# Four-layer graph neural network with sum and max aggregation over edges

A Trainium2 kernel in raw Bass, and a series of changes to it. Each change is traced through the code, then its result is given.

The engines run separate programs ordered by named semaphores. During setup SP loads the edge lists, DVE packs them into keys, Pool gathers windows of keys, and PE multiplies one-hot rows into blocks of adjacency counts. ACT copies each block into a staging slot and SP stores it to DRAM; `cells_ready`, `cells_copied`, `block_stored` and `stage_free` pass the buffers along. `ok_i` records whether every count and window fitted: if so, sum passes multiply the stored blocks with the node features, and otherwise they gather a row for each edge, as the max passes do. `edge_buf` holds `msg`, `run` and `ea` for the edge passes and `parts` for the dense passes.

## The inputs

The reference program's inputs, by name, type and shape:

~~~text
x: float32 [6250, 96]
src: int32 [200000]
dst: int32 [200000]
edge_attr_32: float32 [200000, 32]
L0_gnn_W1_l: float32 [96, 96]
L0_gnn_b1: float32 [96]
L0_gnn_W1_r: float32 [96, 96]
L0_gnn_W2_l: float32 [96, 96]
L0_gnn_b2: float32 [96]
L0_gnn_W2_r: float32 [96, 96]
L1_gnn_W_self: float32 [96, 96]
L1_gnn_W_neigh: float32 [96, 96]
L1_gnn_b: float32 [96]
L2_gnn_W1_msg: float32 [96, 96]
L2_gnn_W1_edge: float32 [32, 96]
L2_gnn_W1_root: float32 [96, 96]
L2_gnn_b1: float32 [96]
L2_gnn_W2_msg: float32 [96, 96]
L2_gnn_W2_edge: float32 [32, 96]
L2_gnn_W2_root: float32 [96, 96]
L2_gnn_b2: float32 [96]
L3_gnn_W1: float32 [96, 96]
L3_gnn_b1: float32 [96]
L3_gnn_W2: float32 [96, 96]
L3_gnn_b2: float32 [96]
L3_gnn_gn1_w: float32 [96]
L3_gnn_gn1_b: float32 [96]
L3_gnn_gn1_a: float32 [96]
L3_gnn_gn2_w: float32 [96]
L3_gnn_gn2_b: float32 [96]
L3_gnn_gn2_a: float32 [96]
~~~

## The kernel

This version passes the check below. Parts that the changes do not touch are left out, as marked.

~~~python
from contextlib import ExitStack
import concourse.bass as bass
from concourse import mybir
P = 128
N, E, D, DE = 6250, 200000, 96, 32
TILES = -(-N // P)
NPAD = TILES * P
GROUP = 7
GROUPS = TILES // GROUP
HALF = 16
STEP = 2 * HALF
STEPS = -(-E // (P * STEP))
SLOTS = STEPS * STEP
TAIL = E - (P - 1) * SLOTS
MAIN, REST = 112, 15
QUAD = P // DE
BIG = 3.4028235e38
PAD_NODE = 8191
SRC_BITS = 13
WIN = 8
WINDOWS = NPAD // WIN
ROW = 32
ROWS = P * SLOTS // ROW
WIN_TILES = 3
WIN_ROWS = WIN_TILES * P // ROW
WIN_GROUP = 112
WIN_GROUPS = WINDOWS // WIN_GROUP
WIN_BLOCKS = TILES // WIN_GROUPS
QUARTER = 4
HOT_ROWS = QUARTER * WIN_TILES
CELLS = WIN * TILES
MAX_COUNT = 16.0
A_BUFS = 4
PARTS = 3
EPS = 1e-5
WEIGHTS = ["L0_gnn_W1_l", "L0_gnn_W1_r", "L0_gnn_W2_l", "L0_gnn_W2_r", "L1_gnn_W_self",
           "L1_gnn_W_neigh", "L2_gnn_W1_msg", "L2_gnn_W1_root", "L2_gnn_W2_msg",
           "L2_gnn_W2_root", "L3_gnn_W1", "L3_gnn_W2"]
BIASES = {"L0_gnn_W1_l": "L0_gnn_b1", "L0_gnn_W2_l": "L0_gnn_b2", "L1_gnn_W_self": "L1_gnn_b",
          "L2_gnn_W1_root": "L2_gnn_b1", "L2_gnn_W2_root": "L2_gnn_b2",
          "L3_gnn_W1": "L3_gnn_b1", "L3_gnn_W2": "L3_gnn_b2"}
NORMS = ["L3_gnn_gn1_w", "L3_gnn_gn1_b", "L3_gnn_gn1_a", "L3_gnn_gn2_w", "L3_gnn_gn2_b",
         "L3_gnn_gn2_a"]
STAGES = [
# ... lines 45 to 68 left out
def numbered():
    seen = {}
    for i, s in enumerate(STAGES):
        yield i, seen.get(s[0], 0), s
        seen[s[0]] = seen.get(s[0], 0) + 1
PASSES = [s for s in STAGES if s[0] == "edges"]
LOADS = 2 + len(WEIGHTS) + len(BIASES) + 2 * QUAD + len(NORMS)
class Chain:
    def __init__(self, engine, sem):
        self.engine, self.sem, self.n, self.reg, self.per = engine, sem, 0, None, 0
    def __call__(self, ins):
        self.n += 1
        ins.then_inc(self.sem, 1)
        self.engine.wait_ge(self.sem, self.n if self.reg is None else self.reg * self.per + self.n)
    def enter(self, reg, per, first=0):
        self.reg, self.per, self.at, self.first = reg, per, self.n, first
        self.n -= first * per
    def leave(self, trips):
        assert self.n == self.at + self.per - self.first * self.per
        self.n, self.reg = self.at + self.per * trips, None
def place(k):
    how = PASSES[k][2]
    return how, sum(s[2] == how for s in PASSES[:k])
def build(nc, a, out):
    f32, bf16, i32, f8 = mybir.dt.float32, mybir.dt.bfloat16, mybir.dt.int32, mybir.dt.float8e4
    ALU = mybir.AluOpType
    ACT = mybir.ActivationFunctionType
    AX = mybir.AxisListType
    with ExitStack() as ctx:
        def sb(name, shape, dt=f32):
            return ctx.enter_context(nc.sbuf_tensor(name, shape, dt))
        def sem(name):
            return ctx.enter_context(nc.semaphore(name))
        table = nc.dram_tensor("table", (NPAD, D), f32, kind="Internal").ap()
        running = nc.dram_tensor("running", (P * SLOTS, D), f32, kind="Internal").ap()
        keys = nc.dram_tensor("keys", (ROWS, ROW), i32, kind="Internal").ap()
        sample_rows = nc.dram_tensor("sample_rows", (P, SLOTS // ROW), f32, kind="Internal").ap()
        starts = nc.dram_tensor("starts", (NPAD + 1,), f32, kind="Internal").ap()
        adjacency = nc.dram_tensor("adjacency", (TILES, P, TILES * P // 2), bf16, kind="Internal").ap()
        edge_tail = nc.dram_tensor("edge_tail", (SLOTS, DE), f32, kind="Internal").ap()
# ... lines 109 to 112 left out
        tmp = sb("tmp_sb", [P, TILES, D])
        node_tile = {"x": x, "h": h, "h2": h2, "agg": agg, "agg2": tmp}
        src = sb("src_sb", [P, SLOTS + STEP], i32)
        dst_f = sb("dst_f", [P, SLOTS])
        keep = sb("keep", [P, SLOTS])
        idx_stage = sb("idx_stage", [P, 2, HALF], i32)
        keep_stage = sb("keep_stage", [P, 2, HALF])
        edge_buf = sb("edge_buf", [P, 2 * HALF * (2 * D + DE)])
        msg = edge_buf[:, 0:2 * HALF * D].rearrange("p (b s f) -> p b s f", b=2, f=D)
        run = edge_buf[:, 2 * HALF * D:4 * HALF * D].rearrange("p (b s f) -> p b s f", b=2, f=D)
        ea = edge_buf[:, 4 * HALF * D:].rearrange("p (b s f) -> p b s f", b=2, f=DE)
        parts = edge_buf[:, 0:TILES * PARTS * D // 2].bitcast(bf16).rearrange("p (t k f) -> p t k f", k=PARTS, f=D)
        a_buf = sb("a_buf", [P, A_BUFS, TILES, P], f8)
        part_sum = sb("part_sum", [P, 2, D])
        eaT = sb("eaT", [P, 2, HALF // QUAD, P])
        fix_row = sb("fix_row", [P, D])
        fixed = sb("fixed", [P, D])
        chainT = sb("chainT", [D, P + 1])
        ident = sb("ident", [P, P])
        ones = sb("ones", [P, P])
        over = sb("over", [P, 4 * TILES])
        neg_max = sb("neg_max", [P, 1])
        bad = sb("bad", [P, 2])
        ok_i = sb("ok_i", [P, 1], i32)
        edges_i = sb("edges_i", [1, 1], i32)
        win_i = sb("win_i", [WIN_GROUP, WIN_GROUPS], i32)
        v_w = sb("v_w", [WIN_GROUP, WIN_GROUPS])
        v_n = sb("v_n", [P, TILES])
        node_i = sb("node_i", [P, TILES], i32)
# ... lines 142 to 145 left out
        idx_w = sb("idx_w", [WIN_GROUP, WIN_GROUPS], i32)
        idx_n = sb("idx_n", [P, TILES], i32)
        need_w = sb("need_w", [WIN_GROUP, WIN_GROUPS])
        base_w = sb("base_w", [WIN_GROUP, WIN_GROUPS])
        ramp = sb("ramp", [WIN_GROUP, WIN_GROUPS, WIN_ROWS], i32)
        ramp_f = sb("ramp_f", [WIN_GROUP, WIN_GROUPS, WIN_ROWS])
        rows_w = sb("rows_w", [WIN_GROUP, WIN_GROUPS, WIN_ROWS], i32)
        cols = sb("cols", [P, 2, HOT_ROWS * P // (WIN * QUARTER), 2], mybir.dt.int16)
        start_n = sb("start_n", [P, TILES])
        iota_c = sb("iota_c", [P, CELLS], mybir.dt.int16)
        def inside(tile, at, shape, dt):
            n = 1
            for v in shape[1:]:
                n *= v
            size = {f32: 4, i32: 4, bf16: 2, f8: 1}[dt]
            assert at * 4 + n * size <= TILES * D * 4 and n * size % 4 == 0
            v = tile[:, :, :].rearrange("p t f -> p (t f)")[0:shape[0], at:at + n * size // 4]
            v = v if dt == f32 else v.bitcast(dt)
            names = "abcd"[:len(shape) - 1]
            if len(names) == 1:
                return v
            return v.rearrange(f"p ({' '.join(names)}) -> p {' '.join(names)}",
                               **{c: m for c, m in zip(names, shape[1:])})
        part_i = inside(agg, 0, [P, SLOTS], i32)
        key_i = inside(h2, 0, [P, SLOTS], i32)
        near_w = inside(agg, SLOTS, [WIN_GROUP, WIN_GROUPS, P], f32)
        samples_w = inside(agg, SLOTS + WIN_GROUPS * P, [WIN_GROUP, WIN_GROUPS, SLOTS // ROW], f32)
        keys_w = inside(agg, 2 * SLOTS, [WIN_GROUP, WIN_GROUPS, ROW], i32)
        near_n = inside(tmp, SLOTS, [P, TILES, P], bf16)
        samples_n = inside(x, 0, [P, TILES, SLOTS // ROW], f32)
        keys_n = inside(x, TILES * TILES, [P, TILES, ROW], i32)
        a_stage = inside(h, 0, [P, TILES, P], f8)
        win_keys = inside(h, SLOTS, [WIN_GROUP, 2, WIN_TILES * P], i32)
        win_tmp = inside(h, SLOTS + 2 * WIN_TILES * P, [WIN_GROUP, 2, WIN_TILES * P], i32)
        decoded = inside(h, SLOTS + 4 * WIN_TILES * P, [WIN_GROUP, 2, 2, WIN_TILES * P], f32)
        colsT = inside(h2, 0, [P, 2, WINDOWS // QUARTER, WIN_TILES, QUARTER], f32)
        cell_hot = inside(tmp, 0, [P, 2, HOT_ROWS, CELLS], bf16)
        low_hot = inside(agg, 0, [P, 2, HOT_ROWS, P], bf16)
        junk = inside(agg, HOT_ROWS * P, [P, 2, QUARTER * CELLS], f32)
        count = sb("count", [P, TILES])
        end_i = sb("end_i", [P, TILES], i32)
        some = sb("some", [P, TILES])
        mean_scale = sb("mean_scale", [P, TILES])
        stat = sb("stat", [P, 2, TILES])
        prev_i = sb("prev_i", [P, 1], i32)
# ... lines 191 to 204 left out
        ps = ctx.enter_context(nc.psum_tensor("ps", [P, 8, 512], f32))
# ... lines 206 to 290 left out
        EDGE_PARTS = [(0, MAIN), (MAIN, P - 1), (P - 1, P)]
        def by_tile(v):
            return v.rearrange("(t p) f -> p t f", p=P)
# ... lines 294 to 297 left out
        LAST = TILES - 1
        LAST_N = N - LAST * P
        block = ctx.enter_context(nc.Block())
        @block.sync
        def _(sp):
            def load_edges(to, v, done):
                for p0, p1 in EDGE_PARTS:
                    part = v[p0 * SLOTS:min(p1 * SLOTS, E)]
                    w = part.shape[0] // (p1 - p0)
                    sp.dma_start(to[p0:p1, 0:w], part.rearrange("(p s) -> p s", s=w)).then_inc(done, 16)
            def store_running(r, hf, q, n):
                sp.wait_ge(q["scanned"][hf], r + STEPS * n + 2)
                sp.dma_start(running_rows[:, bass.ds(r * (STEP * D) + hf * HALF * D, HALF * D)],
                             run[:, hf, :, :].rearrange("p s f -> p (s f)")).then_inc(q["stored"][hf], 16)
            def load_attributes(r, hf):
                at = bass.ds(r * (STEP * DE) + hf * HALF * DE, HALF * DE)
                for p0, p1 in EDGE_PARTS:
                    v = a["edge_attr_32"][p0 * SLOTS:p1 * SLOTS, :] if p1 < P else edge_tail
                    sp.dma_start(ea[p0:p1, hf, :, :].rearrange("p s f -> p (s f)"),
                                 v.rearrange("(p s) f -> p (s f)", s=SLOTS)[:, at]).then_inc(ea_loaded[hf], 16)
            sp.sem_inc(stage_free, 1)
            sp.wait_ge(zeroed, 1)
            for i, q in enumerate(sets.values()):
                for hf in range(2):
                    sp.dma_start(running_rows[:, (2 * i + hf) * HALF * D:(2 * i + hf + 1) * HALF * D],
                                 run[:, hf, :, :].rearrange("p s f -> p (s f)")).then_inc(q["stored"][hf], 16)
            load_edges(dst_i, a["dst"], dst_loaded)
            with nc.allow_non_contiguous_dma(reason="one word for each partition"):
                sp.dma_start(prev_i[1:P, :], a["dst"][SLOTS - 1:(P - 1) * SLOTS:SLOTS].unsqueeze(1)
                             ).then_inc(dst_loaded, 16)
            load_edges(src, a["src"], src_loaded)
            sp.wait_ge(keys_made, 1)
            sp.dma_start(keys.rearrange("(p r) c -> p (r c)", p=P), key_i).then_inc(keys_stored, 16)
            sp.dma_start(sample_rows, samples[:, :]).then_inc(keys_stored, 16)
            sp.dma_start(edge_tail[0:TAIL, :], a["edge_attr_32"][E - TAIL:E, :]).then_inc(loaded, 16)
            sp.dma_start(edge_tail[TAIL:SLOTS, :].rearrange("(p q) f -> p (q f)", p=64),
                         run[0:64, :, :, :].rearrange("p a s f -> p (a s f)")[:, 0:(SLOTS - TAIL) * DE // 64]
                         ).then_inc(loaded, 16)
            for i, name in enumerate(WEIGHTS):
                sp.dma_start(w_all[0:D, i, :], a[name]).then_inc(loaded, 16)
                if name in BIASES:
                    sp.dma_start(w_all[D:D + 1, i, :], a[BIASES[name]].unsqueeze(0)).then_inc(loaded, 16)
            for i, name in enumerate(("L2_gnn_W1_edge", "L2_gnn_W2_edge")):
                for q in range(QUAD):
                    sp.dma_start(w_edge[q * DE:(q + 1) * DE, i, q, :], a[name]).then_inc(loaded, 16)
            for i, name in enumerate(NORMS):
                sp.dma_start(norm_p[:, i, :], a[name].unsqueeze(0).to_broadcast([P, D])).then_inc(loaded, 16)
            def store_blocks(first, end):
                with sp.Fori(first, end) as r:
                    sp.wait_ge(cells_copied, r * 4 + 4 + 2)
                    sp.sem_inc(marks, 1)
                    sp.dma_start(adjacency[bass.ds(r, 1), :, :].rearrange("a p n -> (a p) n"),
                                 a_stage.rearrange("p t n -> p (t n)").bitcast(bf16)).then_inc(block_stored, 16)
                    sp.wait_ge(block_stored, r * 16 + 16)
                    sp.sem_inc(stage_free, 1)
            store_blocks(0, 6 * WIN_BLOCKS)
            sp.wait_ge(starts_made, 1)
            with nc.allow_non_contiguous_dma(reason="single words: one for each node"):
                sp.dma_start(starts[1:NPAD + 1].rearrange("(t p) -> p t", p=P), find_n[1][:, :]
                             ).then_inc(starts_stored, 16)
                sp.dma_start(starts[0:1].unsqueeze(0), keep[0:1, 0:1]).then_inc(starts_stored, 16)
                sp.wait_ge(starts_stored, 32)
                sp.dma_start(start_n[:, :], starts[0:NPAD].rearrange("(t p) -> p t", p=P)).then_inc(starts_loaded, 16)
            store_blocks(6 * WIN_BLOCKS, TILES)
            sp.wait_ge(ok_ready, 1)
            dense = sp.value_load(ok_i[0:1, 0:1], min_val=0, max_val=1)
            for i, k, stage in numbered():
                if stage[0] != "edges":
                    continue
                how, n = place(k)
                q = sets[how]
                if how == "sum":
                    with sp.If(dense):
                        with sp.Fori(0, GROUPS) as r:
                            for b in range(GROUP):
                                uses = len(range(b % A_BUFS, GROUP, A_BUFS))
                                sp.wait_ge(a_used[b % A_BUFS], r * uses + uses * GROUPS * n + b // A_BUFS + 1)
                                sp.dma_start(a_buf[:, b % A_BUFS, :, :].rearrange("p t n -> p (t n)").bitcast(bf16),
                                             adjacency[bass.ds(r * GROUP + b, 1), :, :].rearrange("a p n -> (a p) n")
                                             ).then_inc(a_loaded[b % A_BUFS], 16)
                    with sp.Else():
                        sp.wait_ge(stage_done, i)
# ... lines 380 to 399 left out
        @block.gpsimd
        def _(pool):
            pool.memset(ident[:, :], 0.0).then_inc(pool_made, 1)
            pool.wait_ge(pool_made, 1)
            pool.affine_select(out=ident[:, :], in_=ident[:, :], compare_op=ALU.not_equal, fill=1.0,
                               base=0, pattern=[[-1, P]], channel_multiplier=1)
            pool.iota(iota_c[:, :], pattern=[[1, CELLS]], base=0, channel_multiplier=0)
            pool.iota(win_i[:, :], pattern=[[WIN_GROUP, WIN_GROUPS]], base=0, channel_multiplier=1)
            pool.iota(ramp[:, :, :], pattern=[[0, WIN_GROUPS], [1, WIN_ROWS]], base=0, channel_multiplier=0)
            pool.iota(node_i[:, :], pattern=[[P, TILES]], base=1, channel_multiplier=1)
            pool.iota(start_i[:, :], pattern=[[0, 1]], base=0, channel_multiplier=SLOTS).then_inc(ready, 1)
            def gather(to, frm, idx, done):
                pool.indirect_dma_start(to, None, frm, bass.IndirectOffsetOnAxis(ap=idx, axis=0)
                                        ).then_inc(done, 16)
            pool.wait_ge(keys_stored, 32)
            for i, (to, frm, idx) in enumerate(((samples_w, sample_rows, idx_w), (keys_w, keys, idx_w))):
                pool.wait_ge(find_ready, i + 1)
                for g in range(WIN_GROUPS):
                    gather(to[:, g, :], frm, idx[:, g:g + 1], found[i])
            pool.wait_ge(rows_ready, 1)
            for g in range(WIN_GROUPS):
                if g >= 2:
                    pool.wait_ge(decoded_ready, g - 1)
                for row in range(WIN_ROWS):
                    gather(win_keys[:, g % 2, row * ROW:(row + 1) * ROW], keys, rows_w[:, g, row:row + 1],
                           win_gathered[g % 2])
            for i, (to, frm) in enumerate(((samples_n, sample_rows), (keys_n, keys))):
                pool.wait_ge(find_ready, i + 3)
                for t in range(TILES):
                    gather(to[:, t, :], frm, idx_n[:, t:t + 1], found[i + 2])
            pool.wait_ge(nodes_found, 1)
            pool.dma_start(x[:, 0:LAST, :], by_tile(a["x"][0:LAST * P, :])).then_inc(x_loaded, 16)
            pool.dma_start(x[0:LAST_N, LAST, :], a["x"][LAST * P:N, :]).then_inc(x_loaded, 16)
            def edge_pass(q, n):
                with pool.Fori(0, STEPS) as r:
                    for hf in range(2):
                        pool.wait_ge(q["table_stored"], 16 * (n + 1))
                        pool.wait_ge(q["idx_ready"][hf], r + (STEPS + 1) * n + 1)
                        pool.wait_ge(q["scanned"][hf], r + STEPS * n + 1)
                        pool.sem_inc(marks, 1)
                        for s in range(HALF):
                            gather(msg[:, hf, s, :], table, idx_stage[:, hf, s:s + 1], q["gathered"][n][hf])
                for hf in range(2):
                    pool.wait_ge(q["stored"][hf], 16 * STEPS * (n + 1) + 16)
                gather(fix_row[:, :], running, first_i[:, :], q["row_gathered"])
                pool.wait_ge(q["row_fixed"], n + 1)
                pool.indirect_dma_start(running, bass.IndirectOffsetOnAxis(ap=first_i[:, :], axis=0),
                                        fixed[:, :], None).then_inc(q["row_stored"], 16)
                pool.wait_ge(q["row_stored"], 16 * (n + 1))
                for t in range(TILES):
                    gather(agg[:, t, :], running, end_i[:, t:t + 1], q["agg_gathered"])
            pool.wait_ge(ok_ready, 1)
            dense = pool.value_load(ok_i[0:1, 0:1], min_val=0, max_val=1)
            for i, k, stage in numbered():
# ... lines 454 to 462 left out
        def _(act):
            for s in (lhs_ready, *eaT_ready):
                act.sem_inc(s, 1)
            act.sem_inc(cells_copied, 2)
            def copy_keys(g):
                act.wait_ge(dec_turned, g + 1)
                at = slice(g * WIN_GROUP // QUARTER, (g + 1) * WIN_GROUP // QUARTER)
                for v in range(2):
                    act.copy(colsT[:, v, at, :, :].rearrange("p q j w -> p j q w"),
                             ps_dec[:, v, :, :].rearrange("p j (q w) -> p j q w", w=QUARTER)
                             ).then_inc(colsT_ready, 1)
            copy_keys(0)
            for g in range(WIN_GROUPS):
                if g + 1 < WIN_GROUPS:
                    copy_keys(g + 1)
                with act.Fori(g * WIN_BLOCKS, (g + 1) * WIN_BLOCKS) as r:
                    act.wait_ge(stage_free, r + 1)
                    for c in range(4):
                        cells = ps_cells[:, c % 2, :, :]
                        act.wait_ge(cells_ready, r * 4 + c + 3)
                        act.activation(junk[:, c % 2, :].rearrange("p (w c) -> p w c", c=CELLS), cells, ACT.Relu,
                                       bias=neg_max[:, :], accum_out=over[:, bass.ds(r * 4 + c, 1)])
                        act.copy(a_stage[:, :, c * 32:(c + 1) * 32].rearrange("p t (w d) -> p w d t", d=WIN),
                                 cells.rearrange("p w (d t) -> p w d t", t=TILES), saturate=False
                                 ).then_inc(cells_copied, 1)
            roots = 0
            for i, k, stage in numbered():
                act.wait_ge(stage_done, i)
                if stage[0] in ("norm", "graphnorm"):
                    roots += 1
                    v = stat[:, 1, :] if stage[0] == "norm" else g_b[:, :]
                    act.wait_ge(std_in, roots)
                    act.activation(v, v, ACT.Sqrt).then_inc(std_out, 1)
                elif stage[0] == "project":
                    n = len(stage[1])
                    with act.Fori(0, GROUPS) as r:
                        act.wait_ge(transposed, r + GROUPS * k + 1)
                        for j, (name, _) in enumerate(stage[1]):
                            last = act.copy(node_stage[:, j, :, :],
                                            node_tile[name][:, bass.ds(r * GROUP, GROUP), :])
                        last.then_inc(staged, 1)
                        act.wait_ge(transposed, r + GROUPS * k + 2)
                        act.wait_ge(projected, r + GROUPS * k + 1)
                        for j in range(n):
                            last = act.copy(nodeT[0:D, j, :, :], ps_nodeT[j])
                        last.then_inc(lhs_ready, 1)
                elif stage[0] == "edges" and stage[2] == "max":
                    m = place(k)[1]
                    with act.Fori(0, STEPS) as r:
                        for hf in range(2):
                            act.wait_ge(ea_turned[hf], r + STEPS * m + 1)
                            act.wait_ge(edge_ready[hf], r + STEPS * m + 1)
                            act.copy(eaT[:, hf, :, :], ps_eaT[hf]).then_inc(eaT_ready[hf], 1)
        @block.tensor
        def _(pe):
# ... lines 518 to 523 left out
            pe.transpose(ps_firsts, firsts[:, :], ident[:, :]).then_inc(firsts_turned, 1)
            pe.wait_ge(wide_ready, 1)
            pe.transpose(ps_lastT, wide[:, :], ident[:, :]).then_inc(wideT_ready, 1)
            def turn_keys(g):
                pe.wait_ge(decoded_ready, g + 1)
                if g:
                    pe.wait_ge(colsT_ready, 2 * g)
                    if g >= 2:
                        pe.wait_ge(cells_copied, 4 * WIN_BLOCKS * (g - 1) + 2)
                else:
                    pe.wait_ge(crossT_copied, 1)
                for v in range(2):
                    for j in range(WIN_TILES):
                        last = pe.transpose(ps_dec[:, v, j, :], decoded[:, g % 2, v, j * P:(j + 1) * P],
                                            ident[0:WIN_GROUP, 0:WIN_GROUP])
                last.then_inc(dec_turned, 1)
            turn_keys(0)
            for g in range(WIN_GROUPS):
                if g + 1 < WIN_GROUPS:
                    turn_keys(g + 1)
                pe.wait_ge(colsT_ready, 2 * min(g + 2, WIN_GROUPS))
                with pe.Fori(g * WIN_BLOCKS, (g + 1) * WIN_BLOCKS) as r:
                    for c in range(4):
                        pe.wait_ge(build_hot, r * 4 + c + 2)
                        pe.wait_ge(cells_copied, r * 4 + c + 1)
                        for w in range(QUARTER):
                            for j in range(WIN_TILES):
                                m = j * QUARTER + w
                                last = pe.matmul(ps_cells[:, c % 2, w, :], low_hot[:, c % 2, m, :],
                                                 cell_hot[:, c % 2, m, :], start=(j == 0), stop=(j == WIN_TILES - 1))
                        last.then_inc(cells_ready, 1)
            pe.wait_ge(bad_ready, 1)
            pe.matmul(ps_bad, ones[:, :], bad[:, 0:1], start=True, stop=True).then_inc(bad_summed, 1)
            pe.wait_ge(ok_ready, 1)
            dense = pe.value_load(ok_i[0:1, 0:1], min_val=0, max_val=1)
            def dense_pass(n):
                pe.wait_ge(parts_ready, n + 1)
                with pe.Fori(0, GROUPS) as r:
                    for b in range(GROUP):
                        buf = b % A_BUFS
                        uses = len(range(buf, GROUP, A_BUFS))
                        pe.wait_ge(a_loaded[buf], r * (16 * uses) + 16 * (uses * GROUPS * n + b // A_BUFS + 1))
                        pe.wait_ge(acc_used, r * GROUP + TILES * n + b + 1)
                        pe.sem_inc(marks, 1)
# ... lines 568 to 572 left out
            def mend(q, n):
                pe.wait_ge(q["scanned"][1], STEPS * (n + 1) + 1)
                pe.transpose(ps_lastT, run[:, 1, HALF - 1, :], ident[:, :]).then_inc(q["lastT_ready"], 1)
                pe.wait_ge(q["chain_ready"], n + 1)
                pe.transpose(ps_carry, chainT[:, 0:P], ident[0:D, 0:D]).then_inc(q["carry_ready"], 1)
# ... lines 578 to 627 left out
        def _(dve):
# ... lines 629 to 635 left out
            def end_stage(ins, i):
                ins.then_inc(stage_done, 1)
                dve.wait_ge(stage_done, i + 1)
            def over_tiles(v):
                return v.unsqueeze(1).to_broadcast([P, TILES, D])
            def over_features(v):
                return v.unsqueeze(2).to_broadcast([P, TILES, D])
            for v, value in ((src, 0), (dst_i, PAD_NODE), (prev_i, -1), (ones, 1.0),
                             (w_edge, 0.0), (w_all[D:D + 1, :, :], 0.0), (nodeT[D:D + 1, :, :, :], 1.0),
                             (chainT[:, 0:1], 0.0), (edge_buf, 0.0), (bad, 0.0), (neg_max, -MAX_COUNT), (keep[:, 0:1], 0.0)):
                last = dve.memset(v if isinstance(v, bass.AP) else v[tuple(slice(None) for _ in v.shape)], value)
            last.then_inc(zeroed, 1)
            dve.wait_ge(zeroed, 1)
            dve.wait_ge(ready, 1)
            dve.wait_ge(dst_loaded, 64)
            chain(dve.tensor_copy(dst_f[:, :], dst_i))
            dve.tensor_copy(firsts[:, :], dst_f[:, 0:1].to_broadcast([P, P])).then_inc(firsts_wide, 1)
            dve.tensor_copy(samples[:, :], dst_f[:, 0:SLOTS:ROW])
            dve.wait_ge(src_loaded, 48)
            chain(dve.tensor_scalar(part_i, dst_i, SRC_BITS, None, ALU.logical_shift_left))
            dve.tensor_tensor(key_i, part_i, src[:, 0:SLOTS], ALU.bitwise_or).then_inc(keys_made, 1)
            def below(near, table_row, v, rows):
                shape = [near.shape[0], near.shape[1], near.shape[2]]
                chain(dve.tensor_tensor(near, table_row, v.unsqueeze(2).to_broadcast(shape), ALU.is_lt))
                chain(dve.tensor_reduce(rows, near, AX.X, ALU.add))
            def find_partition(v, near, find):
                n, g = v.shape[0], v.shape[1]
                below(near, firsts[0:n, :].unsqueeze(1).to_broadcast([n, g, P]), v, find[0][:, :])
                chain(dve.tensor_scalar(find[0][:, :], find[0][:, :], -1.0, 0.0, ALU.add, ALU.max))
            def find_row(v, rows, find, idx):
                below(rows, rows, v, find[1][:, :])
                chain(dve.tensor_scalar(find[1][:, :], find[1][:, :], -1.0, 0.0, ALU.add, ALU.max))
                chain(dve.scalar_tensor_tensor(out=find[0][:, :], in0=find[0][:, :], scalar=float(SLOTS // ROW),
                                               in1=find[1][:, :], op0=ALU.mult, op1=ALU.add))
                dve.tensor_copy(idx[:, :], find[0][:, :]).then_inc(find_ready, 1)
            def count_below(v, rows_i, near, find):
                chain(dve.tensor_scalar(rows_i, rows_i, SRC_BITS, None, ALU.logical_shift_right))
                below(near, rows_i, v, find[1][:, :])
# ... lines 674 to 679 left out
            find_partition(v_n[:, :], near_n, find_n)
            dve.wait_ge(found[0], 16 * WIN_GROUPS)
            find_row(v_w[:, :], samples_w, find_w, idx_w)
            chain(dve.tensor_copy(ramp_f[:, :, :], ramp[:, :, :]))
            chain(dve.tensor_scalar(base_w[:, :], win_i[:, :], -float(CELLS), None, ALU.mult))
            dve.wait_ge(found[1], 16 * WIN_GROUPS)
            count_below(v_w[:, :], keys_w, near_w[:, :, 0:ROW], find_w)
            chain(dve.tensor_scalar(find_w[1][:, :], find_w[1][:, :], float(ROW), None, ALU.is_ge))
# ... lines 688 to 703 left out
            chain(dve.tensor_copy(first_i[:, :], first_f))
            dve.tensor_copy(wide[:, :], cross.to_broadcast([P, D])).then_inc(wide_ready, 1)
            dve.wait_ge(wideT_ready, 1)
            dve.tensor_copy(crossT[:, :], ps_lastT).then_inc(crossT_copied, 1)
            def decode(g):
                par = g % 2
                d, t = win_tmp[:, 0, :], win_tmp[:, 1, :]
                dve.wait_ge(win_gathered[par], 16 * WIN_ROWS * (g // 2 + 1))
                key = win_keys[:, par, :]
                chain(dve.tensor_scalar(d, key, SRC_BITS, None, ALU.logical_shift_right))
                chain(dve.tensor_scalar(t, key, 7, 63, ALU.logical_shift_right, ALU.bitwise_and))
                if g >= 2:
                    dve.wait_ge(dec_turned, g - 1)
                chain(dve.scalar_tensor_tensor(out=decoded[:, par, 0, :], in0=d, scalar=float(TILES), in1=t,
                                               op0=ALU.mult, op1=ALU.add))
                chain(dve.tensor_scalar(decoded[:, par, 0, :], decoded[:, par, 0, :], base_w[:, g:g + 1], None,
                                        ALU.add))
                chain(dve.tensor_scalar(need_w[:, g:g + 1], decoded[:, par, 0, WIN_TILES * P - 1:WIN_TILES * P],
                                        float(CELLS), None, ALU.is_lt))
                chain(dve.tensor_scalar(d, key, P - 1, None, ALU.bitwise_and))
                dve.tensor_copy(decoded[:, par, 1, :], d).then_inc(decoded_ready, 1)
                dve.wait_ge(decoded_ready, g + 1)
            def one_hot(to, v, c):
                n = to.shape[2]
                shape = [P, HOT_ROWS, n // 2, 2]
                return dve.tensor_tensor(
                    to.rearrange("p m (n t) -> p m n t", t=2),
                    iota_c[:, 0:n].rearrange("p (n t) -> p n t", t=2).unsqueeze(1).to_broadcast(shape),
                    cols[:, v, c * HOT_ROWS:(c + 1) * HOT_ROWS, :].unsqueeze(2).to_broadcast(shape), ALU.is_equal)
            decode(0)
            for g in range(WIN_GROUPS):
                if g + 1 < WIN_GROUPS:
                    decode(g + 1)
                dve.wait_ge(colsT_ready, 2 * g + 2)
                with dve.Fori(g * WIN_BLOCKS, (g + 1) * WIN_BLOCKS) as r:
                    chain.enter(r, 1, g * WIN_BLOCKS)
                    dve.wait_ge(build_hot, r * 4 + 1)
                    n = cols.shape[2]
                    chain(dve.tensor_scalar(
                        cols[:, :, :, :],
                        colsT.rearrange("p v q j w -> p v (q j w)")[:, :, bass.ds(r * n, n)].unsqueeze(3)
                        .to_broadcast([P, 2, n, 2]), -1.0, float(CELLS), ALU.max, ALU.min))
                    for c in range(4):
                        dve.wait_ge(cells_ready, r * 4 + c + 1)
                        one_hot(cell_hot[:, c % 2, :, :], 0, c)
                        one_hot(low_hot[:, c % 2, :, :], 1, c).then_inc(build_hot, 1)
                    chain.leave(WIN_BLOCKS)
                if g == 4:
                    dve.wait_ge(found[2], 16 * TILES)
                    find_row(v_n[:, :], samples_n, find_n, idx_n)
                if g == 5:
                    dve.wait_ge(found[3], 16 * TILES)
# ... lines 756 to 769 left out
            dve.wait_ge(x_loaded, 32)
            dve.wait_ge(cells_copied, 4 * TILES + 2)
            dve.wait_ge(block_stored, 16 * TILES)
            chain(dve.tensor_reduce(bad[0:WIN_GROUP, 0:1], need_w[:, :], AX.X, ALU.max))
            chain(dve.tensor_reduce(bad[:, 1:2], over[:, :], AX.X, ALU.max))
            dve.tensor_tensor(bad[:, 0:1], bad[:, 0:1], bad[:, 1:2], ALU.max).then_inc(bad_ready, 1)
            dve.wait_ge(bad_summed, 1)
            dve.tensor_scalar(ok_i[:, :], ps_bad, 0.0, None, ALU.is_equal).then_inc(ok_ready, 1)
            dve.wait_ge(ok_ready, 1)
            dense = dve.value_load(ok_i[0:1, 0:1], min_val=0, max_val=1)
            end_stage(dve.tensor_copy(col[:, 7:8], col[:, 7:8]), 0)
            masks = [keep[:, :], crossT[:, :], join]
            def dense_pass(n, source, scale):
# ... lines 783 to 788 left out
                with dve.Fori(0, GROUPS) as r:
                    step.enter(r, GROUP)
                    for b in range(GROUP):
                        buf = b % A_BUFS
                        uses = len(range(buf, GROUP, A_BUFS))
                        dve.wait_ge(a_used[buf], r * uses + uses * GROUPS * n + b // A_BUFS + 2)
                        dve.wait_ge(acc_used, r * GROUP + TILES * n + b + GROUP)
                        step(dve.tensor_reduce(part_sum[:, b % 2, :],
# ... lines 797 to 803 left out
            def edge_pass(how, n, scale):
# ... lines 805 to 810 left out
                with dve.Fori(0, STEPS) as r:
                    step.enter(r, 2 * HALF)
                    for hf in range(2):
                        step(dve.tensor_copy(keep_stage[:, hf, :], keep[:, bass.ds(r * STEP + hf * HALF, HALF)]))
                        dve.wait_ge(q["gathered"][n][hf], r * (16 * HALF) + 16 * HALF)
                        dve.tensor_copy(idx_stage[:, hf, :], src[:, bass.ds(r * STEP + STEP + hf * HALF, HALF)]
                                        ).then_inc(q["idx_ready"][hf], 1)
                        if how == "max":
# ... lines 819 to 821 left out
                            dve.wait_ge(edge_used, r * 2 + 2 * STEPS * n + hf + 2)
                        dve.wait_ge(q["stored"][hf], r * 16 + 16 * STEPS * n + 16)
                        prev = run[:, 1 - hf, HALF - 1, :]
                        for s in range(HALF):
# ... lines 826 to 887 left out
                    def mask_pads():
                        chain(dve.tensor_scalar(tmp[:, LAST, :], tmp[:, LAST, :], valid, None, ALU.mult))
                    def sum_nodes(v):
                        dve.tensor_reduce(g_sum[:, :], v[:, :, :].rearrange("p t f -> p f t"), AX.X,
                                          ALU.add).then_inc(sum_in, 1)
# ... lines 893 to 936 left out
_INS = ["x", "src", "dst", "edge_attr_32", "L2_gnn_W1_edge", "L2_gnn_W2_edge"] + WEIGHTS + list(BIASES.values()) + NORMS
def kernel(**inputs):
# ... lines 939 to 943 left out
    for name in _INS:
        v = np.ascontiguousarray(inputs[name])
        arrays[f"in_{name}"] = v
        aps[name] = nc.dram_tensor(f"in_{name}", v.shape, mybir.dt.from_np(v.dtype), kind="ExternalInput").ap()
    out = nc.dram_tensor("out", (N, D), mybir.dt.float32, kind="ExternalOutput").ap()
# ... lines 949 to 952 left out
~~~

## The check

Each version is built for the chip and then run in the instruction-level simulator with its race detector on. The run must end, and the outputs must be finite and agree with the reference within bounds. A version can fail by a data race (a PSUM bank conflict among them), a semaphore race, a deadlock, NaN or inf, wrong values, a read of memory that it has not written, or a refusal by the build. The simulator fills memory that was never written with NaN and refuses most reads of bytes that still belong to an earlier tile.

## Change 1, to the kernel above

~~~diff
--- before.py
+++ after.py
@@ -27,7 +27,6 @@
 WIN_GROUPS = WINDOWS // WIN_GROUP
 WIN_BLOCKS = TILES // WIN_GROUPS
 QUARTER = 4
-HOT_ROWS = QUARTER * WIN_TILES
 CELLS = WIN * TILES
 MAX_COUNT = 16.0
 A_BUFS = 4
@@ -130,6 +129,8 @@
         chainT = sb("chainT", [D, P + 1])
         ident = sb("ident", [P, P])
         ones = sb("ones", [P, P])
+        iota_i = sb("iota_i", [P, P], i32)
+        iota_b = sb("iota_b", [P, P], bf16)
         over = sb("over", [P, 4 * TILES])
         neg_max = sb("neg_max", [P, 1])
         bad = sb("bad", [P, 2])
@@ -150,7 +151,7 @@
         ramp = sb("ramp", [WIN_GROUP, WIN_GROUPS, WIN_ROWS], i32)
         ramp_f = sb("ramp_f", [WIN_GROUP, WIN_GROUPS, WIN_ROWS])
         rows_w = sb("rows_w", [WIN_GROUP, WIN_GROUPS, WIN_ROWS], i32)
-        cols = sb("cols", [P, 2, HOT_ROWS * P // (WIN * QUARTER), 2], mybir.dt.int16)
+        cols = sb("cols", [P, 2, WIN_TILES, P // WIN])
         start_n = sb("start_n", [P, TILES])
         iota_c = sb("iota_c", [P, CELLS], mybir.dt.int16)
         def inside(tile, at, shape, dt):
@@ -178,10 +179,10 @@
         win_keys = inside(h, SLOTS, [WIN_GROUP, 2, WIN_TILES * P], i32)
         win_tmp = inside(h, SLOTS + 2 * WIN_TILES * P, [WIN_GROUP, 2, WIN_TILES * P], i32)
         decoded = inside(h, SLOTS + 4 * WIN_TILES * P, [WIN_GROUP, 2, 2, WIN_TILES * P], f32)
-        colsT = inside(h2, 0, [P, 2, WINDOWS // QUARTER, WIN_TILES, QUARTER], f32)
-        cell_hot = inside(tmp, 0, [P, 2, HOT_ROWS, CELLS], bf16)
-        low_hot = inside(agg, 0, [P, 2, HOT_ROWS, P], bf16)
-        junk = inside(agg, HOT_ROWS * P, [P, 2, QUARTER * CELLS], f32)
+        colsT = inside(h2, 0, [P, 2, WIN_TILES, WINDOWS], f32)
+        cell_hot = inside(tmp, 0, [P, 2, QUARTER * WIN_TILES, CELLS], bf16)
+        low_hot = inside(agg, 0, [P, 2, QUARTER * WIN_TILES, P], bf16)
+        junk = inside(agg, QUARTER * WIN_TILES * P, [P, 2, QUARTER * CELLS], f32)
         count = sb("count", [P, TILES])
         end_i = sb("end_i", [P, TILES], i32)
         some = sb("some", [P, TILES])
@@ -403,6 +404,7 @@
             pool.wait_ge(pool_made, 1)
             pool.affine_select(out=ident[:, :], in_=ident[:, :], compare_op=ALU.not_equal, fill=1.0,
                                base=0, pattern=[[-1, P]], channel_multiplier=1)
+            pool.iota(iota_i[:, :], pattern=[[1, P]], base=0, channel_multiplier=0)
             pool.iota(iota_c[:, :], pattern=[[1, CELLS]], base=0, channel_multiplier=0)
             pool.iota(win_i[:, :], pattern=[[WIN_GROUP, WIN_GROUPS]], base=0, channel_multiplier=1)
             pool.iota(ramp[:, :, :], pattern=[[0, WIN_GROUPS], [1, WIN_ROWS]], base=0, channel_multiplier=0)
@@ -466,11 +468,7 @@
             act.sem_inc(cells_copied, 2)
             def copy_keys(g):
                 act.wait_ge(dec_turned, g + 1)
-                at = slice(g * WIN_GROUP // QUARTER, (g + 1) * WIN_GROUP // QUARTER)
-                for v in range(2):
-                    act.copy(colsT[:, v, at, :, :].rearrange("p q j w -> p j q w"),
-                             ps_dec[:, v, :, :].rearrange("p j (q w) -> p j q w", w=QUARTER)
-                             ).then_inc(colsT_ready, 1)
+                act.copy(colsT[:, :, :, g * WIN_GROUP:(g + 1) * WIN_GROUP], ps_dec).then_inc(colsT_ready, 1)
             copy_keys(0)
             for g in range(WIN_GROUPS):
                 if g + 1 < WIN_GROUPS:
@@ -527,7 +525,7 @@
             def turn_keys(g):
                 pe.wait_ge(decoded_ready, g + 1)
                 if g:
-                    pe.wait_ge(colsT_ready, 2 * g)
+                    pe.wait_ge(colsT_ready, g)
                     if g >= 2:
                         pe.wait_ge(cells_copied, 4 * WIN_BLOCKS * (g - 1) + 2)
                 else:
@@ -723,30 +721,26 @@
                 chain(dve.tensor_scalar(d, key, P - 1, None, ALU.bitwise_and))
                 dve.tensor_copy(decoded[:, par, 1, :], d).then_inc(decoded_ready, 1)
                 dve.wait_ge(decoded_ready, g + 1)
-            def one_hot(to, v, c):
-                n = to.shape[2]
-                shape = [P, HOT_ROWS, n // 2, 2]
-                return dve.tensor_tensor(
-                    to.rearrange("p m (n t) -> p m n t", t=2),
-                    iota_c[:, 0:n].rearrange("p (n t) -> p n t", t=2).unsqueeze(1).to_broadcast(shape),
-                    cols[:, v, c * HOT_ROWS:(c + 1) * HOT_ROWS, :].unsqueeze(2).to_broadcast(shape), ALU.is_equal)
             decode(0)
             for g in range(WIN_GROUPS):
                 if g + 1 < WIN_GROUPS:
                     decode(g + 1)
-                dve.wait_ge(colsT_ready, 2 * g + 2)
+                dve.wait_ge(colsT_ready, g + 1)
                 with dve.Fori(g * WIN_BLOCKS, (g + 1) * WIN_BLOCKS) as r:
                     chain.enter(r, 1, g * WIN_BLOCKS)
                     dve.wait_ge(build_hot, r * 4 + 1)
-                    n = cols.shape[2]
-                    chain(dve.tensor_scalar(
-                        cols[:, :, :, :],
-                        colsT.rearrange("p v q j w -> p v (q j w)")[:, :, bass.ds(r * n, n)].unsqueeze(3)
-                        .to_broadcast([P, 2, n, 2]), -1.0, float(CELLS), ALU.max, ALU.min))
+                    chain(dve.tensor_copy(cols[:, :, :, :], colsT[:, :, :, bass.ds(r * (P // WIN), P // WIN)]))
                     for c in range(4):
                         dve.wait_ge(cells_ready, r * 4 + c + 1)
-                        one_hot(cell_hot[:, c % 2, :, :], 0, c)
-                        one_hot(low_hot[:, c % 2, :, :], 1, c).then_inc(build_hot, 1)
+                        for j in range(WIN_TILES):
+                            for w in range(QUARTER):
+                                dve.tensor_scalar(cell_hot[:, c % 2, j * QUARTER + w, :], iota_c[:, :],
+                                                  cols[:, 0, j, c * QUARTER + w:c * QUARTER + w + 1], None, ALU.is_equal)
+                        dve.tensor_tensor(
+                            low_hot[:, c % 2, :, :].rearrange("p (j w) n -> p j w n", w=QUARTER),
+                            iota_b[:, :].unsqueeze(1).unsqueeze(1).to_broadcast([P, WIN_TILES, QUARTER, P]),
+                            cols[:, 1, :, c * QUARTER:(c + 1) * QUARTER].unsqueeze(3)
+                            .to_broadcast([P, WIN_TILES, QUARTER, P]), ALU.is_equal).then_inc(build_hot, 1)
                     chain.leave(WIN_BLOCKS)
                 if g == 4:
                     dve.wait_ge(found[2], 16 * TILES)
~~~

The change builds `cell_hot` with one `tensor_scalar` per row and `low_hot` with one comparison against a new `iota_b`, drops the clamp on `cols`, and lays out `colsT` so that `copy_keys` signals once per group. Two things are to be checked: whether every wait on `colsT_ready` asks for a count that `copy_keys` has reached by then, and whether `iota_b` holds the column numbers before `low_hot` is built.

`copy_keys` now ends in a single `.then_inc(colsT_ready, 1)`, so the count is 1 after group 0 and 2 after group 1. `turn_keys(1)` waits for 1 and DVE's first group waits for 1; both counts arrive. The diff leaves `pe.wait_ge(colsT_ready, 2 * min(g + 2, WIN_GROUPS))` alone, and for group 0 it asks for 4. ACT has given 2 and then stands at `cells_ready`, which needs PE's matmuls, so PE cannot enter its block loop.

That circle is not what is met first. Of the PE work in these loops DVE's first rows need `turn_keys(0)` alone, which PE issues ahead of its wait. No matmul stands before DVE's first rows, since the first matmul itself waits for their `build_hot`.

DVE writes 12 rows of `cell_hot` and reaches `low_hot`, whose first input is `iota_b`. The diff creates that tensor and names it twice: in its `sb` line and in this read. Pool fills `iota_i`, a separate i32 tensor, and nothing converts it. The comparison reads columns that no instruction has written.

Verdict: it reads memory that it has not written, or goes out of bounds.

Result: the version read memory that it had not written, or went out of bounds.

~~~text
RuntimeError: Attempt to read data for sbuf tensor iota_b (id: 26) accessed memory that's uninitialized
~~~

## Change 2, to the kernel above

~~~diff
--- before.py
+++ after.py
@@ -320,7 +320,7 @@
             for i, q in enumerate(sets.values()):
                 for hf in range(2):
                     sp.dma_start(running_rows[:, (2 * i + hf) * HALF * D:(2 * i + hf + 1) * HALF * D],
-                                 run[:, hf, :, :].rearrange("p s f -> p (s f)")).then_inc(q["stored"][hf], 16)
+                                 edge_buf[:, 0:HALF * D]).then_inc(q["stored"][hf], 16)
             load_edges(dst_i, a["dst"], dst_loaded)
             with nc.allow_non_contiguous_dma(reason="one word for each partition"):
                 sp.dma_start(prev_i[1:P, :], a["dst"][SLOTS - 1:(P - 1) * SLOTS:SLOTS].unsqueeze(1)
~~~

The change makes the initial zero stores into `running_rows` read the first `HALF * D` words of `edge_buf` in place of the halves of `run`. Two things are to be checked: whether those words are zero when each of the stores reads them, and whether the first later write to them, through `msg` or `parts`, is ordered after all the stores counted on `stored`.

DVE's setup loop clears all of `edge_buf` with one memset, and the last memset of that loop increments `zeroed`. VectorE's queue is strict FIFO, and SP passes `sp.wait_ge(zeroed, 1)` before the stores. Words 0 to 1535 are half 0 of `msg`; `run` begins at word 3072. The gathers into `msg` and the dense passes come after `ok_ready` in their programs, so up to there the words stay zero.

SP issues the `keys` and `sample_rows` stores after these stores on its one queue. Both have 128 rows on each side, so they use 16 engines. The Trainium skill, "DMA: Bandwidth & Descriptors", says that when a later descriptor of an engine's queue completes, an earlier one has finished reading.

Pool passes `pool.wait_ge(keys_stored, 32)`, the full count of both, long before `edge_pass` gathers into `msg`. DVE passes `dve.wait_ge(block_stored, 16 * TILES)`, which is 784 from later stores of the same queue, before any dense pass fills `parts`. Every initial read is over by then.

Verdict: it passes the check.

Result: the version passed the check.

## Change 3, to the kernel above

~~~diff
--- before.py
+++ after.py
@@ -117,12 +117,16 @@
         keep = sb("keep", [P, SLOTS])
         idx_stage = sb("idx_stage", [P, 2, HALF], i32)
         keep_stage = sb("keep_stage", [P, 2, HALF])
-        edge_buf = sb("edge_buf", [P, 2 * HALF * (2 * D + DE)])
+        EDGE_WORDS, BLOCK_WORDS = 2 * HALF * (2 * D + DE), TILES * P // 4
+        edge_and_blocks = sb("edge_and_blocks", [P, EDGE_WORDS + A_BUFS * BLOCK_WORDS])
+        edge_buf = edge_and_blocks[:, 0:EDGE_WORDS]
         msg = edge_buf[:, 0:2 * HALF * D].rearrange("p (b s f) -> p b s f", b=2, f=D)
         run = edge_buf[:, 2 * HALF * D:4 * HALF * D].rearrange("p (b s f) -> p b s f", b=2, f=D)
         ea = edge_buf[:, 4 * HALF * D:].rearrange("p (b s f) -> p b s f", b=2, f=DE)
         parts = edge_buf[:, 0:TILES * PARTS * D // 2].bitcast(bf16).rearrange("p (t k f) -> p t k f", k=PARTS, f=D)
-        a_buf = sb("a_buf", [P, A_BUFS, TILES, P], f8)
+        a_buf = edge_and_blocks[:, EDGE_WORDS:].bitcast(f8).rearrange("p (a t n) -> p a t n", t=TILES, n=P)
+        block_stage = (edge_and_blocks[:, EDGE_WORDS + (A_BUFS - WIN_BLOCKS) * BLOCK_WORDS:].bitcast(f8)
+                       .rearrange("p (a t n) -> p a t n", t=TILES, n=P))
         part_sum = sb("part_sum", [P, 2, D])
         eaT = sb("eaT", [P, 2, HALF // QUAD, P])
         fix_row = sb("fix_row", [P, D])
@@ -174,7 +178,6 @@
         near_n = inside(tmp, SLOTS, [P, TILES, P], bf16)
         samples_n = inside(x, 0, [P, TILES, SLOTS // ROW], f32)
         keys_n = inside(x, TILES * TILES, [P, TILES, ROW], i32)
-        a_stage = inside(h, 0, [P, TILES, P], f8)
         win_keys = inside(h, SLOTS, [WIN_GROUP, 2, WIN_TILES * P], i32)
         win_tmp = inside(h, SLOTS + 2 * WIN_TILES * P, [WIN_GROUP, 2, WIN_TILES * P], i32)
         decoded = inside(h, SLOTS + 4 * WIN_TILES * P, [WIN_GROUP, 2, 2, WIN_TILES * P], f32)
@@ -315,7 +318,7 @@
                     v = a["edge_attr_32"][p0 * SLOTS:p1 * SLOTS, :] if p1 < P else edge_tail
                     sp.dma_start(ea[p0:p1, hf, :, :].rearrange("p s f -> p (s f)"),
                                  v.rearrange("(p s) f -> p (s f)", s=SLOTS)[:, at]).then_inc(ea_loaded[hf], 16)
-            sp.sem_inc(stage_free, 1)
+            sp.sem_inc(stage_free, WIN_BLOCKS)
             sp.wait_ge(zeroed, 1)
             for i, q in enumerate(sets.values()):
                 for hf in range(2):
@@ -331,7 +334,7 @@
             sp.dma_start(sample_rows, samples[:, :]).then_inc(keys_stored, 16)
             sp.dma_start(edge_tail[0:TAIL, :], a["edge_attr_32"][E - TAIL:E, :]).then_inc(loaded, 16)
             sp.dma_start(edge_tail[TAIL:SLOTS, :].rearrange("(p q) f -> p (q f)", p=64),
-                         run[0:64, :, :, :].rearrange("p a s f -> p (a s f)")[:, 0:(SLOTS - TAIL) * DE // 64]
+                         edge_buf[0:64, 0:(SLOTS - TAIL) * DE // 64]
                          ).then_inc(loaded, 16)
             for i, name in enumerate(WEIGHTS):
                 sp.dma_start(w_all[0:D, i, :], a[name]).then_inc(loaded, 16)
@@ -343,14 +346,16 @@
             for i, name in enumerate(NORMS):
                 sp.dma_start(norm_p[:, i, :], a[name].unsqueeze(0).to_broadcast([P, D])).then_inc(loaded, 16)
             def store_blocks(first, end):
-                with sp.Fori(first, end) as r:
-                    sp.wait_ge(cells_copied, r * 4 + 4 + 2)
-                    sp.sem_inc(marks, 1)
-                    sp.dma_start(adjacency[bass.ds(r, 1), :, :].rearrange("a p n -> (a p) n"),
-                                 a_stage.rearrange("p t n -> p (t n)").bitcast(bf16)).then_inc(block_stored, 16)
-                    sp.wait_ge(block_stored, r * 16 + 16)
-                    sp.sem_inc(stage_free, 1)
-            store_blocks(0, 6 * WIN_BLOCKS)
+                with sp.Fori(first, end) as g:
+                    for i in range(WIN_BLOCKS):
+                        sp.wait_ge(cells_copied, g * (4 * WIN_BLOCKS) + 4 * i + 4 + 2)
+                        sp.sem_inc(marks, 1)
+                        sp.dma_start(adjacency[bass.ds(g * WIN_BLOCKS + i, 1), :, :].rearrange("a p n -> (a p) n"),
+                                     block_stage[:, i, :, :].rearrange("p t n -> p (t n)").bitcast(bf16)
+                                     ).then_inc(block_stored, 16)
+                        sp.wait_ge(block_stored, g * (16 * WIN_BLOCKS) + 16 * i + 16)
+                        sp.sem_inc(stage_free, 1)
+            store_blocks(0, 6)
             sp.wait_ge(starts_made, 1)
             with nc.allow_non_contiguous_dma(reason="single words: one for each node"):
                 sp.dma_start(starts[1:NPAD + 1].rearrange("(t p) -> p t", p=P), find_n[1][:, :]
@@ -358,7 +363,7 @@
                 sp.dma_start(starts[0:1].unsqueeze(0), keep[0:1, 0:1]).then_inc(starts_stored, 16)
                 sp.wait_ge(starts_stored, 32)
                 sp.dma_start(start_n[:, :], starts[0:NPAD].rearrange("(t p) -> p t", p=P)).then_inc(starts_loaded, 16)
-            store_blocks(6 * WIN_BLOCKS, TILES)
+            store_blocks(6, WIN_GROUPS)
             sp.wait_ge(ok_ready, 1)
             dense = sp.value_load(ok_i[0:1, 0:1], min_val=0, max_val=1)
             for i, k, stage in numbered():
@@ -482,7 +487,8 @@
                         act.wait_ge(cells_ready, r * 4 + c + 3)
                         act.activation(junk[:, c % 2, :].rearrange("p (w c) -> p w c", c=CELLS), cells, ACT.Relu,
                                        bias=neg_max[:, :], accum_out=over[:, bass.ds(r * 4 + c, 1)])
-                        act.copy(a_stage[:, :, c * 32:(c + 1) * 32].rearrange("p t (w d) -> p w d t", d=WIN),
+                        to = block_stage[:, bass.ds(r - g * WIN_BLOCKS, 1), :, c * 32:(c + 1) * 32]
+                        act.copy(to.rearrange("p a t (w d) -> p (a w) d t", d=WIN),
                                  cells.rearrange("p w (d t) -> p w d t", t=TILES), saturate=False
                                  ).then_inc(cells_copied, 1)
             roots = 0
~~~

The change replaces `a_stage` with `WIN_BLOCKS` slots of `block_stage`, laid over `a_buf` and the end of `edge_buf`, and takes the `edge_tail` padding from the start of `edge_buf`. Two things are to be checked: whether `stage_free` frees a slot only after its store has ended, and whether the initial stores from `run` have ended before any copy into `block_stage` writes the bytes they read.

A slot is `BLOCK_WORDS` = 1568 words. `block_stage` begins at word 7168 - 3 * 1568 = 2464, and its seven slots end at 13440. ACT writes block r into slot r mod 7 once `stage_free` reaches r + 1. SP gives 7 at the start and 1 after each block's `block_stored` wait, which asks for 16 per block so far. Count r + 1 therefore means that r - 6 stores have ended, block r - 7 among them, the slot's former holder.

The initial stores read `run`, words 3072 to 6143, inside slots 0 to 2. ACT runs `copy_keys(0)` before any block copy: `dec_turned` needs `decoded_ready`, that needs 192 on `win_gathered[0]`, and Pool issues those gathers behind `pool.wait_ge(keys_stored, 32)`. The two stores counted there follow the initial ones on SP's queue over 16 engines. By the Trainium skill, "DMA: Bandwidth & Descriptors", their completion means that the earlier reads have finished.

The padding store is issued later, but it reads words 0 to 351, below 2464. SP loads `a_buf` after `store_blocks` has awaited its last store, and DVE awaits 784 on `block_stored` before it raises `ok_ready` or fills `parts`.

Verdict: it passes the check.

Result: the version passed the check.

## Change 4, on top of change 3

~~~diff
--- before.py
+++ after.py
@@ -323,7 +323,7 @@
             for i, q in enumerate(sets.values()):
                 for hf in range(2):
                     sp.dma_start(running_rows[:, (2 * i + hf) * HALF * D:(2 * i + hf + 1) * HALF * D],
-                                 run[:, hf, :, :].rearrange("p s f -> p (s f)")).then_inc(q["stored"][hf], 16)
+                                 edge_buf[:, 0:HALF * D]).then_inc(q["stored"][hf], 16)
             load_edges(dst_i, a["dst"], dst_loaded)
             with nc.allow_non_contiguous_dma(reason="one word for each partition"):
                 sp.dma_start(prev_i[1:P, :], a["dst"][SLOTS - 1:(P - 1) * SLOTS:SLOTS].unsqueeze(1)
@@ -471,8 +471,8 @@
             act.sem_inc(cells_copied, 2)
             def copy_keys(g):
                 act.wait_ge(dec_turned, g + 1)
-                at = slice(g * WIN_GROUP // QUARTER, (g + 1) * WIN_GROUP // QUARTER)
                 for v in range(2):
+                    at = bass.ds(g * (WIN_GROUP // QUARTER), WIN_GROUP // QUARTER)
                     act.copy(colsT[:, v, at, :, :].rearrange("p q j w -> p j q w"),
                              ps_dec[:, v, :, :].rearrange("p j (q w) -> p j q w", w=QUARTER)
                              ).then_inc(colsT_ready, 1)
~~~

The change makes the initial stores into `running_rows` read the first `HALF * D` words of `edge_buf`, and writes the `colsT` slice in `copy_keys` with `bass.ds`. Two things are to be checked: whether no write through `block_stage`, `msg` or `parts` reaches those words before the stores counted on `stored` have read them, and whether `bass.ds` selects the same entries of `colsT` as the slice did.

`edge_buf[:, 0:HALF * D]` is words 0 to 1535, cleared by the memset that precedes `zeroed`, which SP awaits. `block_stage` begins at word 7168 - 3 * 1568 = 2464, so no block copy touches them. Half 0 of `msg` and `parts` do cover them. Pool gathers into `msg` only behind its own `pool.wait_ge(keys_stored, 32)`, and DVE's dense pass stands behind `dve.wait_ge(block_stored, 16 * TILES)`, which is 784.

Both semaphores are raised by stores that SP issues after the initial ones on the same queue, with 128 rows and so 16 engines. On each engine's queue the completion of a later descriptor means that earlier ones have finished reading. The initial reads precede both writers.

In `copy_keys` the old slice ran from `g * WIN_GROUP // QUARTER` = 28g to 28(g + 1). The new `bass.ds` starts at 28g and counts 28. For g from 0 to 6 this covers entries 0 to 195 of a dimension of `WINDOWS // QUARTER` = 196. `colsT_ready` still rises by 2 for each group.

Verdict: it passes the check.

Result: the version passed the check.

## Change 5, on top of change 4

~~~diff
--- before.py
+++ after.py
@@ -476,21 +476,23 @@
                     act.copy(colsT[:, v, at, :, :].rearrange("p q j w -> p j q w"),
                              ps_dec[:, v, :, :].rearrange("p j (q w) -> p j q w", w=QUARTER)
                              ).then_inc(colsT_ready, 1)
-            copy_keys(0)
-            for g in range(WIN_GROUPS):
-                if g + 1 < WIN_GROUPS:
-                    copy_keys(g + 1)
-                with act.Fori(g * WIN_BLOCKS, (g + 1) * WIN_BLOCKS) as r:
-                    act.wait_ge(stage_free, r + 1)
+            def copy_blocks(g):
+                for i in range(WIN_BLOCKS):
+                    act.wait_ge(stage_free, g * WIN_BLOCKS + i + 1)
                     for c in range(4):
                         cells = ps_cells[:, c % 2, :, :]
-                        act.wait_ge(cells_ready, r * 4 + c + 3)
+                        act.wait_ge(cells_ready, g * (4 * WIN_BLOCKS) + 4 * i + c + 3)
                         act.activation(junk[:, c % 2, :].rearrange("p (w c) -> p w c", c=CELLS), cells, ACT.Relu,
-                                       bias=neg_max[:, :], accum_out=over[:, bass.ds(r * 4 + c, 1)])
-                        to = block_stage[:, bass.ds(r - g * WIN_BLOCKS, 1), :, c * 32:(c + 1) * 32]
-                        act.copy(to.rearrange("p a t (w d) -> p (a w) d t", d=WIN),
+                                       bias=neg_max[:, :],
+                                       accum_out=over[:, bass.ds(g * (4 * WIN_BLOCKS) + 4 * i + c, 1)])
+                        act.copy(block_stage[:, i, :, c * 32:(c + 1) * 32].rearrange("p t (w d) -> p w d t", d=WIN),
                                  cells.rearrange("p w (d t) -> p w d t", t=TILES), saturate=False
                                  ).then_inc(cells_copied, 1)
+            copy_keys(0)
+            with act.Fori(0, WIN_GROUPS - 1) as g:
+                copy_keys(g + 1)
+                copy_blocks(g)
+            copy_blocks(WIN_GROUPS - 1)
             roots = 0
             for i, k, stage in numbered():
                 act.wait_ge(stage_done, i)
~~~

The change rolls the ScalarE loop over groups into one `act.Fori`, with the blocks of a group unrolled in `copy_blocks` and the last group done after the loop. Two things are to be checked: whether the counts awaited on `dec_turned`, `stage_free` and `cells_ready` equal the former ones for every group, and whether the indices computed from `g` address the same parts of `colsT`, `over` and `block_stage`.

`copy_keys(0)` stays in front. Trip g of `act.Fori(0, WIN_GROUPS - 1)`, with g from 0 to 5, issues `copy_keys(g + 1)` and then `copy_blocks(g)`; `copy_blocks(WIN_GROUPS - 1)` follows the loop. Inside the loop `dec_turned` is awaited at g + 2, that is 2 to 7, and PE raises it once per `turn_keys`. For block r = 7g + i, `g * WIN_BLOCKS + i + 1` is r + 1, and `g * (4 * WIN_BLOCKS) + 4 * i + c + 3` is 4r + c + 3. These are the counts that the replaced loop asked for. The increments keep their order too: 2 on `colsT_ready` per group, 14 in all, and 4 on `cells_copied` per block.

The slice of `colsT` starts at 28(g + 1) and has 28 entries, so the trips cover 28 to 195 and `copy_keys(0)` covers 0 to 27. The column of `over` is 28g + 4i + c = 4r + c, ending at 195 of 196. The slot of `block_stage` is i, equal to the former `r - g * WIN_BLOCKS`. Every address and wait is preserved.

Verdict: it passes the check.

Result: the version passed the check.
